# A change to a kernel

A Trainium2 kernel in raw Bass for eight cores. Each change is traced through the code before it is run; then its result is given, and at the end why.

## The inputs

From the reference program:

~~~python
kernel_name = 'mk_seq_preln_d1_jaxref_2048_dafc48'
def setup_inputs(seed: int = 0):
    np.random.seed(seed)
    _w = jnp.asarray
    def _L0_attn_setup():
        import jax, jax.numpy as jnp
        import numpy as np
        B, S, H = (8, 1024, 2048)
        NH, DK, DV = (16, 128, 128)
        EPS = 1e-05
        def _rms_norm(x, w):
            norm = jax.lax.rsqrt(jnp.mean(x * x, axis=-1, keepdims=True) + EPS)
            return x * norm * w
        key = jax.random.key(seed)
        ks = jax.random.split(key, 5)
        sc = 0.02
        return {'x': jax.random.normal(ks[0], (B, S, H), dtype=jnp.float32), 'Wq': jax.random.normal(ks[1], (H, NH * DK), dtype=jnp.float32) * sc, 'Wf': jax.random.normal(ks[2], (H, NH * DK), dtype=jnp.float32) * sc, 'Wi': jax.random.normal(ks[3], (H, H), dtype=jnp.float32) * sc, 'Wo': jax.random.normal(ks[4], (H, H), dtype=jnp.float32) * sc, 'g_weight': jnp.ones((H,), dtype=jnp.float32)}
    _L0_attn_in = _L0_attn_setup()
    def _L0_ffn_setup():
        import jax, jax.numpy as jnp
        import numpy as np
        B, S, D, FF, E = (4, 2048, 2048, 8192, 2)
        key = jax.random.key(seed)
        k0, k1, k2, k3, k4 = jax.random.split(key, 5)
        s = 0.02
        return {'hidden_states': jax.random.normal(k0, (B, S, D), jnp.float32), 'gate_w': jax.random.normal(k1, (E, D), jnp.float32) * s, 'w_gate': jax.random.normal(k2, (E, FF, D), jnp.float32) * s, 'w_up': jax.random.normal(k3, (E, FF, D), jnp.float32) * s, 'w_down': jax.random.normal(k4, (E, D, FF), jnp.float32) * s}
    _L0_ffn_in = _L0_ffn_setup()
    _d = {
        "L0_attn_x": _L0_attn_in["x"],
        "L0_attn_Wq": _L0_attn_in["Wq"],
        "L0_attn_Wf": _L0_attn_in["Wf"],
        "L0_attn_Wi": _L0_attn_in["Wi"],
        "L0_attn_Wo": _L0_attn_in["Wo"],
        "L0_attn_g_weight": _L0_attn_in["g_weight"],
        "L0_ffn_gate_w": _L0_ffn_in["gate_w"],
        "L0_ffn_w_gate": _L0_ffn_in["w_gate"],
        "L0_ffn_w_up": _L0_ffn_in["w_up"],
        "L0_ffn_w_down": _L0_ffn_in["w_down"],
    }
    _x0 = _d["L0_attn_x"]
    _d["L0_attn_x"] = jax.random.normal(jax.random.fold_in(jax.random.key(seed), 1), (8, 2048, 2048), dtype=_x0.dtype)
    del _x0
    return _d
~~~

## The kernel

This version passes the check below. Parts that the changes do not touch are left out, as marked.

~~~python
import math
import numpy as np
from contextlib import ExitStack
import concourse.bass as bass
import concourse.mybir as mybir
from concourse.bass_utils import run_bass_kernel_spmd
F32 = mybir.dt.float32
BF16 = mybir.dt.bfloat16
I32 = mybir.dt.int32
AF = mybir.ActivationFunctionType
ALU = mybir.AluOpType
H = 2048
NK = 16
NH = 16
DK = 128
FF = 8192
NF = FF // 128
NE = 2
EPS = 1e-5
# ... lines 20 to 32 stand in the diff
        if name == set_name:
            eng.add_instruction(mybir.InstLoadActFuncSet(
                name=nc.get_next_instruction_name(), act_func_set_id=idx, ins=[], outs=[]))
            return
    raise ValueError(set_name)
def build_program(T=2048, scratch_kind="Internal"):
    CH = T // 128
    NSL = T // 512
    assert T == 2048
    nc = bass.Bass("TRN2", target_bir_lowering=False)
    def dram(name, shape, dt=F32, kind="ExternalInput"):
        return nc.dram_tensor(name, shape, dt, kind=kind).ap()
# ... lines 45 to 53 left out
    crt = dram("crt", [128, 64])
    ctab = dram("ctab", [128, (NU + len(TILES)) * NU])
    tinit = dram("tinit", [2 * CAP, 2])
    czero = dram("czero", [128, H])
    gwt = dram("gwt", [128, NH])
    cones = dram("cones", [128, 128])
    cident = dram("cident", [128, 128])
    ctri = dram("ctri", [128, 256])
    cbias = dram("cbias", [128, 8])
    q_s = dram("q_s", [T // 128, 128, H], BF16, kind=scratch_kind)
    g_s = dram("g_s", [T // 128, 128, H], F32, kind=scratch_kind)
# ... lines 65 to 74 stand in the diff
        def sem(name):
            return E(nc.semaphore(name))
        onesb = E(nc.sbuf_tensor("onesb", [128, 128], BF16))
        onesf = E(nc.sbuf_tensor("onesf", [128, 128], F32))
        identb = E(nc.sbuf_tensor("identb", [128, 128], BF16))
        trif = E(nc.sbuf_tensor("trif", [128, 256], BF16))
# ... lines 81 to 83 left out
        crts = E(nc.sbuf_tensor("crts", [128, 64], F32))
        idxu = E(nc.sbuf_tensor("idxu", [128, NU], I32))
# ... lines 86 to 90 left out
        def barrier():
            with nc.Block() as blk:
                tgt = bar_n[0] + 5
                def mk(e):
                    e.drain()
# ... lines 96 to 105 left out
        s_c2 = sem("s_c2")
        s_pcg = sem("s_pcg")
# ... lines 108 to 119 left out
        with ExitStack() as ph01:
# ... lines 121 to 125 left out
            with ExitStack() as ph:
                Ep = ph.enter_context
                xsq = [Ep(nc.sbuf_tensor(f"xsq{i}", [128, T], BF16)) for i in range(2)]
                t0a = Ep(nc.sbuf_tensor("t0a", [128, T], F32))
                t0b = Ep(nc.sbuf_tensor("t0b", [128, T], F32))
                ssum = [Ep(nc.psum_tensor(f"ssum{i}", [128, 512], F32)) for i in range(NSL)]
                ssq = [Ep(nc.psum_tensor(f"ssq{i}", [128, 512], F32)) for i in range(NSL)]
                blk = Ep(nc.Block())
                @blk.gpsimd
                def _(g):
                    g.dma_start(out=onesb[:], in_=cones).then_inc(s_cst, 16)
                    g.dma_start(out=identb[:], in_=cident).then_inc(s_cst, 16)
                    g.dma_start(out=trif[:], in_=ctri).then_inc(s_cst, 16)
                    for k in range(NK):
                        g.dma_start(out=xb[:, k * T:(k + 1) * T], in_=x_fm[k]).then_inc(s_x0, 16)
# ... lines 141 to 147 stand in the diff
                    sy.dma_start(out=gwtile[:], in_=gwt).then_inc(s_cpl, 16)
                    sy.dma_start(out=cbt[:], in_=cbias).then_inc(s_cpl, 16)
# ... lines 150 to 158 stand in the diff
                    s_.wait_ge(s_x0, 16 * NK)
                    for k in range(NK):
                        if k >= 2:
# ... lines 162 to 164 left out
                    for ns in range(NSL):
# ... lines 166 to 168 left out
                        s_.drain()
                        s_.activation(rrep[:, sl], t0a[:, sl], AF.Exp, scale=-0.5).then_inc(s_r0, 1)
                @blk.tensor
                def _(t):
                    t.wait_ge(s_cst, 48)
                    t.wait_ge(s_x0, 16 * NK)
                    for k in range(NK):
                        t.wait_ge(s_sq, k + 1)
                        for ns in range(NSL):
# ... lines 178 to 180 left out
                            mm = t.matmul(ssq[ns][:], onesb[:], xsq[k % 2][:, sl],
                                          start=(k == 0), stop=(k == NK - 1))
                        mm.then_inc(s_mst, 1)
                @blk.vector
                def _(v):
                    for ns in range(NSL):
                        v.wait_ge(s_mst, NK)
                        sl = slice(ns * 512, (ns + 1) * 512)
                        v.tensor_scalar(mrep[:, sl], ssum[ns][:], 1.0 / H, None, ALU.mult)
                        v.drain()
                        v.tensor_tensor(t0a[:, sl], mrep[:, sl], mrep[:, sl], ALU.mult)
                        v.drain()
                        v.scalar_tensor_tensor(t0b[:, sl], ssq[ns][:], 1.0 / H, t0a[:, sl],
                                               ALU.mult, ALU.subtract).then_inc(s_v0, 1)
            NT = T // 512
            with ExitStack() as ph:
# ... lines 197 to 204 left out
                pp = [Ep(nc.psum_tensor(f"pp{i}", [128, 512], F32)) for i in range(6)]
# ... lines 206 to 235 left out
                def _(v):
                    v.wait_ge(s_r0, NSL)
                    for k in range(NK):
                        xk = xb[:, k * T:(k + 1) * T]
                        v.tensor_tensor(t1a[:], xk, mrep[:], ALU.subtract)
                        v.drain()
                        v.tensor_tensor(xk, t1a[:], rrep[:], ALU.mult).then_inc(s_ln1, 1)
                        v.drain()
                    nf = 0
                    for gi, (mat, hidx, dd, nt) in enumerate(groups):
# ... lines 246 to 250 left out
                        v.drain()
                        v.scalar_tensor_tensor(stf[gi % 3][:], e_td[:], 0.5, e_tc[gi % 3][:],
                                               ALU.mult, ALU.subtract).then_inc(s_ev2, 1)
                        v.drain()
# ... lines 255 to 268 left out
                def _(t):
                    for gi, (mat, hidx, dd, nt) in enumerate(groups):
                        if gi == 2:
                            t.wait_ge(s_ln1, NK)
                        if gi == 0 or groups[gi - 1][1] != hidx:
                            t.wait_ge(s_wh[hidx % 2], 16 * NK * (hidx // 2 + 1))
# ... lines 275 to 277 left out
                        if mat < 2:
                            dlo = (dd % 8) * 128
                            for k in range(NK):
                                if gi < 2:
                                    t.wait_ge(s_ln1, k + 1)
                                mm = t.matmul(pp[gi % 6][:],
# ... lines 284 to 286 left out
                        else:
                            for k in range(NK):
                                mm = t.matmul(pp[gi % 6][:],
# ... lines 290 to 292 left out
                        mm.then_inc(s_mmP, 1)
# ... lines 294 to 303 left out
                def _(s_):
                    s_.preload_act_table(AF.Silu)
                    for gi, (mat, hidx, dd, nt) in enumerate(groups):
# ... lines 307 to 311 left out
                        if mat == 0:
                            s_.activation(stq[gi % 3][:], pp[gi % 6][:], AF.Silu).then_inc(s_evP, 1)
                        elif mat == 1:
                            s_.activation(e_ta[gi % 3][:], pp[gi % 6][:], AF.Abs)
                            s_.drain()
                            s_.activation(e_tb[gi % 3][:], e_ta[gi % 3][:], AF.Exp, scale=-1.0)
                            s_.drain()
# ... lines 319 to 322 left out
                            s_.drain()
# ... lines 324 to 369 left out
        with ExitStack() as ph:
# ... lines 371 to 437 left out
            def _(s_):
                _preload_set(nc, s_, "natural_log_exp_and_others")
                for ci in range(CH):
# ... lines 441 to 446 left out
                    s_.drain()
                    s_.activation(e1t[:], AA[ci % 2][:], AF.Exp, scale=1.0, bias=bcol(2))
                    s_.drain()
# ... lines 450 to 470 left out
            def _(v):
# ... lines 472 to 474 left out
                v.drain()
                v.engine_nop().then_inc(s_pz, 1)
                for ci in range(CH):
# ... lines 478 to 485 left out
                    v.drain()
# ... lines 487 to 496 left out
                    v.tensor_tensor(qe[:], qsl[:, cc * H:(cc + 1) * H],
                                    e1t[:], ALU.mult).then_inc(s_ke, 1)
                    for pr in range(NH // 2):
                        v.wait_ge(s_s1, 8 * ci + pr + 1)
                        v.tensor_tensor(ssb[:, pr * 256:(pr + 1) * 256], sp[pr % 2][:], trif[:],
                                        ALU.mult).then_inc(s_m1, 1)
# ... lines 503 to 506 left out
                    for hd in range(NH):
                        v.wait_ge(s_s4, 8 * ci + hd // 2 + 1)
                        v.scalar_tensor_tensor(hsl(hst, hd), hsl(hst, hd), ecC[:, hd:hd + 1],
                                               hp[(hd // 2) % 2][:, (hd % 2) * 128:(hd % 2 + 1) * 128],
                                               ALU.mult, ALU.add).then_inc(s_h4, 1)
# ... lines 512 to 584 left out
        with ExitStack() as ph:
# ... lines 586 to 589 left out
            osq = Ep(nc.sbuf_tensor("osq", [128, NH * 512], BF16))
# ... lines 591 to 608 left out
            selb = Ep(nc.sbuf_tensor("selb", [128, CH], BF16))
            cntb = Ep(nc.sbuf_tensor("cntb", [128, CH + 1], BF16))
# ... lines 611 to 617 left out
            oneh = Ep(nc.sbuf_tensor("oneh", [128, NU], F32))
            utab = Ep(nc.sbuf_tensor("utab", [128, NU + len(TILES)], F32))
            pw = [Ep(nc.psum_tensor(f"pw{i}", [128, 512], F32)) for i in range(6)]
            pst = Ep(nc.psum_tensor("pst", [128, CH], F32))
            prk = Ep(nc.psum_tensor("prk", [128, CH + 1], F32))
            blk = Ep(nc.Block())
            @blk.gpsimd
# ... lines 625 to 631 stand in the diff
                        out=tab_d, out_offset=bass.IndirectOffsetOnAxis(ap=posi[:, i:i + 1], axis=0),
                        in_=tokw[:, 2 * i:2 * i + 2], in_offset=None).then_inc(s_tab, 16)
                g.wait_ge(s_tab, 16 * CH)
# ... lines 635 to 671 left out
            def _(s_):
# ... lines 673 to 686 left out
                for i in range(CH):
                    if i % 4 == 0:
                        s_.wait_ge(s_ssq, i // 4 + 1)
                        s_.activation(lnr[:, i:i + 4], pst[:, i:i + 4], AF.Ln, scale=1.0 / H, bias=bcol(0))
                        s_.drain()
# ... lines 692 to 694 left out
                    s_.drain()
# ... lines 696 to 706 left out
            def _(v):
                def rank_to_row(i):
                    v.wait_ge(s_rk, i + 1)
                    v.tensor_tensor(pa[:, i:i + 1], crts[:, i:i + 1], prk[:, i:i + 1], ALU.subtract)
                    v.drain()
                    v.scalar_tensor_tensor(pb[:, i:i + 1], prk[:, i:i + 1], -1.0, pa[:, i:i + 1],
                                           ALU.add, ALU.subtract)
                    v.drain()
                    v.scalar_tensor_tensor(posi[:, i:i + 1], pb[:, i:i + 1], self_[:, i:i + 1],
                                           pa[:, i:i + 1], ALU.mult, ALU.add).then_inc(s_pos, 1)
                v.wait_ge(s_gd, 48)
                v.tensor_tensor(gdt[:], gdt[:], xt[2][:], ALU.subtract)
# ... lines 719 to 725 stand in the diff
                    v.wait_ge(s_r3, i // 4 + 1)
                    v.wait_ge(s_xt[i % 3], 16 * (i // 3 + 1))
                    for db in range(4):
                        v.wait_ge(s_mm3, 4 * i + db + 1)
                        xs_ = x1[:, db * 512:(db + 1) * 512]
                        v.scalar_tensor_tensor(xs_, pw[(4 * i + db) % 6][:], r3t[:, c], xs_,
                                               ALU.mult, ALU.add).then_inc(s_ev3, 1)
                    v.drain()
                    for db in range(4):
                        v.bn_stats(st6[i % 2][:, db * 6:(db + 1) * 6], x1[:, db * 512:(db + 1) * 512])
                    v.drain()
# ... lines 737 to 739 left out
                    v.drain()
# ... lines 741 to 743 left out
                    v.scalar_tensor_tensor(nbt[:, c], mv[i % 2][:, 0:1], -1.0, rlt[:, c],
                                           ALU.mult, ALU.mult).then_inc(s_nb, 1)
                    v.drain()
                    v.tensor_tensor(ndc[:, c], t1c[:, c], rlt[:, c], ALU.mult)
                    v.drain()
                    v.scalar_tensor_tensor(abc_[:, c], ndc[:, c], -1.0, ndc[:, c],
                                           ALU.mult, ALU.max).then_inc(s_nd, 1)
                    v.tensor_single_scalar(self_[:, c], ndc[:, c], 0.0, ALU.is_le)
                    v.tensor_single_scalar(selb[:, c], ndc[:, c], 0.0, ALU.is_le)
                    v.drain()
                    v.tensor_tensor(cntb[:, i + 1:i + 2], cntb[:, c], selb[:, c],
                                    ALU.add).then_inc(s_sel, 1)
# ... lines 756 to 759 left out
                    v.drain()
                    v.reciprocal(tokw[:, 2 * i + 1:2 * i + 2], exc[:, c])
                    v.drain()
# ... lines 763 to 765 left out
                v.drain()
                v.tensor_scalar(thr[:], crts[:, 16:16 + CH], n0t[:, 0:1], None, ALU.is_lt)
                v.drain()
                v.tensor_reduce(p0t[:], thr[:], mybir.AxisListType.X, ALU.add)
                v.drain()
                v.tensor_scalar(oneh[:], crts[:, 32:32 + NU], p0t[:, 0:1], None, ALU.is_equal)
                v.drain()
                ct3 = ctabs[:].rearrange("p (c j) -> p c j", j=NU)
                for c in range(NU + len(TILES)):
                    v.tensor_tensor(ct3[:, c, :], ct3[:, c, :], oneh[:], ALU.mult)
# ... lines 776 to 784 stand in the diff
                def rank(i):
                    t.wait_ge(s_sel, i + 1)
                    if i >= 1:
                        t.wait_ge(s_pos, i)
                    mm = t.matmul(prk[:, i:i + 1], trif[:, 0:128], selb[:, i:i + 1],
                                  start=True, stop=(i == 0))
                    if i >= 1:
                        mm = t.matmul(prk[:, i:i + 1], onesb[:], cntb[:, i:i + 1],
                                      start=False, stop=True)
                    mm.then_inc(s_rk, 1)
                t.wait_ge(s_wo, 16 * NK)
                for i in range(CH):
                    s = i // 4
                    tc = (i % 4) * 128
                    if i % 4 == 0:
# ... lines 800 to 802 left out
                        for j in range(4):
                            for hd in range(NH):
                                c0 = hd * 512 + j * 128
                                mm = t.matmul(pst[:, i + j:i + j + 1], osq[:, c0:c0 + 128],
                                              onesb[:, 0:1], start=(hd == 0), stop=(hd == NH - 1))
                        mm.then_inc(s_ssq, 1)
                    for db in range(4):
# ... lines 810 to 812 left out
                        for k in range(NK):
                            mm = t.matmul(pw[gd % 6][:],
# ... lines 815 to 817 left out
                        mm.then_inc(s_mm3, 1)
# ... lines 819 to 825 left out
        s_tg = [sem("s_tg0"), sem("s_tg1")]
        s_idx = sem("s_idx")
# ... lines 828 to 830 left out
        s_ws = [sem(f"s_ws{i}") for i in range(NSLOT)]
        s_mg = sem("s_mg")
        s_mu = sem("s_mu")
        s_sil = sem("s_sil")
# ... lines 835 to 850 stand in the diff
                        out.append((f, tl, off, w, q == 0, q == len(subs[TILES[tl]]) - 1))
                        off += w
            return out
# ... lines 854 to 919 stand in the diff
                    u = gunits[gi][j]
                    if q >= 2:
                        g.wait_ge(s_tp, 2 * (q - 1))
                    g.indirect_dma_start(
                        out=xg[q % 2][:], out_offset=None, in_=xln_d,
# ... lines 925 to 931 stand in the diff
                    g.indirect_dma_start(
# ... lines 933 to 1000 stand in the diff
                n_tp = [0]
                def fill_xs(j):
                    for hf in range(2):
                        s_.wait_ge(s_tp, n_tp[0] + 1)
                        n_tp[0] += 1
                        dst = xs[:].rearrange("p (k t) -> p k t", k=NK)[
                            :, hf * 8:(hf + 1) * 8, j * 128:(j + 1) * 128]
                        s_.copy(dst, tpv[hf].rearrange("p (k t) -> p k t", k=8)).then_inc(s_xs, 1)
                for j in range(n_a):
# ... lines 1010 to 1060 stand in the diff
                    for hf in range(2):
                        if q >= 1:
                            t.wait_ge(s_xs, 2 * q + hf - 1)
                        for k in range(8):
                            kk = hf * 8 + k
                            mm = t.transpose(tpv[hf][:, k * 128:(k + 1) * 128],
                                             xg[q % 2][:, kk * 128:(kk + 1) * 128], identb[:])
                        mm.then_inc(s_tp, 1)
# ... lines 1069 to 1123 stand in the diff
            e = 0 if bits >> i & 1 else 1
            tab[p0, NU + i] = e
            for _ in range(size):
                tab[p0, u] = nxt[e]
# ... lines 1128 to 1130 left out
def _layout_inputs(L0_attn_x, L0_attn_Wq, L0_attn_Wf, L0_attn_Wi, L0_attn_Wo,
# ... lines 1132 to 1140 left out
    wall[:, :NF, :, :H] = w_gate.reshape(NE, NF, 128, NK, 128).transpose(0, 1, 4, 3, 2).reshape(
        NE, NF, 128, H)
    wall[:, :NF, :, H:] = w_up.reshape(NE, NF, 128, NK, 128).transpose(0, 1, 4, 3, 2).reshape(
        NE, NF, 128, H)
    wall[:, NF:] = w_down.reshape(NE, 4, 512, 8, 8, 128).transpose(0, 1, 3, 5, 4, 2).reshape(
        NE, 32, 128, 2 * H)
    tok = np.arange(T, dtype=np.float32).reshape(T // 128, 128).T
    ctokw = np.zeros((128, T // 128, 2), np.float32)
    ctokw[:, :, 0] = tok
    crt = np.zeros((128, 64), np.float32)
# ... lines 1151 to 1159 stand in the diff
        "wi": kslab(L0_attn_Wi),
        "wo": kslab(L0_attn_Wo),
        "wall": wall,
        "grep": np.ascontiguousarray(np.broadcast_to(gate_w.reshape(NE, 1, H), (NE, 128, H))),
        "ctokw": ctokw.reshape(128, -1),
        "crt": crt,
        "ctab": np.ascontiguousarray(np.broadcast_to(_unit_table().T.reshape(1, -1), (128, (NU + len(TILES)) * NU))),
        "tinit": tinit,
        "czero": np.zeros((128, H), np.float32),
# ... lines 1169 to 1171 left out
        "ctri": np.tile(np.triu(np.ones((128, 128), np.float32)), (1, 2)),
        "cbias": np.tile(np.array([EPS, 1.0, SH + LNC, -SH, SH, 0.0, 0.0, 0.0],
# ... lines 1174 to 1180 left out
        in_maps.append(dict(shared, x_fm=xf, x_tm=xb))
# ... lines 1182 to 1185 left out
    T = L0_attn_x.shape[1]
# ... lines 1187 to 1195 left out
    return np.stack(outs, axis=0)
~~~

## The check

Each version is built for the chip and then run in the instruction-level simulator with its race detector on. The run must end, and the outputs must be finite and agree with the reference within bounds. A version can fail by a data race, a semaphore race, a deadlock, NaN or inf, wrong values, a read of memory that it has not written, or a refusal by the build. The simulator fills memory that was never written with NaN and refuses most reads of bytes that still belong to an earlier tile.

## Change 1, to the kernel above

~~~diff
--- before.py
+++ after.py
@@ -20,13 +20,15 @@
 SH = 50.0
 LNC = math.log(1.0 / math.sqrt(DK))
 ACL = -135.0
-TILES = (6, 5, 3, 2, 1)
-GROUPS = ((0,), (1, 4), (2, 3))
+TILES = (8, 2, 4, 4)
+GROUPS = ((2, 3), (0, 1))
 NU = sum(TILES)
 CAP = NU * 128
 NBLK = 96
-NSLOT = 7
-NSEG = 6
+NSLOT = 6
+FC = 8
+NCH = NF // FC
+PD = CAP - 2048
 def _preload_set(nc, eng, set_name):
     from concourse.hw_specs import get_activation_tables
     for idx, name in enumerate(get_activation_tables(nc.m.arch).keys()):
@@ -65,10 +67,10 @@
     k_s = dram("k_s", [T // 128, 128, H], BF16, kind=scratch_kind)
     v_s = dram("v_s", [T // 128, 128, H], BF16, kind=scratch_kind)
     o_s = dram("o_s", [NH, 128, T], BF16, kind=scratch_kind)
-    x1_d = dram("x1_d", [4 * (T + 128), 512], F32, kind=scratch_kind)
-    xln_d = dram("xln_d", [T + 128, H], BF16, kind=scratch_kind)
+    x1_d = dram("x1_d", [4 * (T + PD), 512], F32, kind=scratch_kind)
+    xln_d = dram("xln_d", [T + PD, H], BF16, kind=scratch_kind)
     tab_d = dram("tab_d", [2 * CAP, 2], F32, kind=scratch_kind)
-    out_s = dram("out_s", [4 * (T + 128), 512], F32, kind="ExternalOutput")
+    out_s = dram("out_s", [4 * (T + PD), 512], F32, kind="ExternalOutput")
     TOP = ExitStack()
     with TOP:
         E = TOP.enter_context
@@ -141,7 +143,8 @@
                     for k in range(NK):
                         g.dma_start(out=wbuf[0][:, k * 1024:(k + 1) * 1024],
                                     in_=wq[k][:, 0:1024]).then_inc(s_wh[0], 16)
-                    g.dma_start(out=xln_d[T:T + 128, :], in_=czero).then_inc(s_pcg, 16)
+                    for r in range(PD // 128):
+                        g.dma_start(out=xln_d[T + 128 * r:T + 128 * (r + 1), :], in_=czero).then_inc(s_pcg, 16)
                 @blk.sync
                 def _(sy):
                     sy.dma_start(out=onesf[:], in_=cones).then_inc(s_cpl, 16)
@@ -150,9 +153,9 @@
                     sy.dma_start(out=tokw[:], in_=ctokw).then_inc(s_c2, 16)
                     sy.dma_start(out=crts[:], in_=crt).then_inc(s_c2, 16)
                     sy.dma_start(out=tab_d, in_=tinit).then_inc(s_c2, 16)
-                    for c in range(4):
-                        sy.dma_start(out=x1_d[4 * T + 128 * c:4 * T + 128 * (c + 1), :],
-                                     in_=czero[:, c * 512:(c + 1) * 512]).then_inc(s_c2, 16)
+                    for r in range(PD // 128):
+                        sy.dma_start(out=x1_d[4 * T + 512 * r:4 * T + 512 * (r + 1), :].rearrange(
+                            "(p c) d -> p (c d)", c=4), in_=czero).then_inc(s_c2, 16)
                 @blk.scalar
                 def _(s_):
                     _preload_set(nc, s_, "natural_log_exp_and_others")
@@ -625,7 +628,7 @@
             def _(g):
                 for k in range(NK):
                     g.dma_start(out=wob[:, k * H:(k + 1) * H], in_=wo[k]).then_inc(s_wo, 16)
-                g.wait_ge(s_c2, 16 * 7)
+                g.wait_ge(s_c2, 16 * (3 + PD // 128))
                 for i in range(CH):
                     g.wait_ge(s_pos, i + 1)
                     g.indirect_dma_start(
@@ -719,7 +722,7 @@
                 v.memset(cntb[:, 0:1], 0.0)
                 v.drain()
                 v.tensor_reduce(gsum[:], gdt[:], mybir.AxisListType.X, ALU.add)
-                v.wait_ge(s_c2, 16 * 7)
+                v.wait_ge(s_c2, 16 * (3 + PD // 128))
                 for i in range(CH):
                     x1 = xt[i % 3]
                     c = slice(i, i + 1)
@@ -776,9 +779,9 @@
                 v.drain()
                 v.tensor_reduce(utab[:], ct3, mybir.AxisListType.X, ALU.add)
                 v.drain()
-                v.tensor_scalar(idxu[:], utab[:, 0:NU], crts[:, 49:50], None, ALU.add)
+                v.tensor_scalar(idxu[:], utab[:, 0:NU], crts[:, 60:61], None, ALU.add)
                 v.tensor_scalar(idxw[:], utab[:, NU:NU + len(TILES)], float(NBLK * 128),
-                                crts[:, 49:50], ALU.mult, ALU.add)
+                                crts[:, 60:61], ALU.mult, ALU.add)
                 v.drain()
             @blk.tensor
             def _(t):
@@ -835,16 +838,17 @@
         s_hm = sem("s_hm")
         s_my = sem("s_my")
         s_ye = sem("s_ye")
-        s_sg = [sem(f"s_sg{i}") for i in range(NSEG)]
-        s_sc = [sem(f"s_sc{i}") for i in range(NSEG)]
         ubase = [sum(TILES[:i]) for i in range(len(TILES))]
-        subs = {6: (3, 3), 5: (3, 2), 3: (3,), 2: (2,), 1: (1,)}
+        subs = {8: (4, 4), 7: (4, 3), 6: (3, 3), 5: (3, 2), 4: (4,), 3: (3,), 2: (2,), 1: (1,)}
         gunits = [[ubase[tl] + j for tl in grp for j in range(TILES[tl])] for grp in GROUPS]
         usl = max(len(g) for g in gunits)
         n_a = len(gunits[0])
+        s_yg = [sem(f"s_yg{j}") for j in range(usl)]
+        s_sc = [sem(f"s_sc{j}") for j in range(usl)]
+        ulead = [sum(len(gunits[j]) for j in range(gi)) for gi in range(len(GROUPS) + 1)]
         def gate_steps(gi):
             out = []
-            for f in range(NF):
+            for f in range(FC):
                 off = 0
                 for tl in GROUPS[gi]:
                     for q, w in enumerate(subs[TILES[tl]]):
@@ -854,66 +858,58 @@
         def down_steps(gi):
             out = []
             for db in range(4):
-                for cb in range(8):
-                    off = 0
-                    for tl in GROUPS[gi]:
-                        out.append((db, cb, tl, off, TILES[tl]))
-                        off += TILES[tl]
+                off = 0
+                for tl in GROUPS[gi]:
+                    out.append((db, tl, off, TILES[tl]))
+                    off += TILES[tl]
             return out
         gsteps = [gate_steps(gi) for gi in range(len(GROUPS))]
         dsteps = [down_steps(gi) for gi in range(len(GROUPS))]
-        gbase = [sum(len(gsteps[j]) for j in range(gi)) for gi in range(len(GROUPS) + 1)]
-        ybase = [sum(32 * len(gunits[j]) for j in range(gi)) for gi in range(len(GROUPS) + 1)]
-        ebase = [sum(4 * len(gunits[j]) for j in range(gi)) for gi in range(len(GROUPS) + 1)]
-        ulead = [sum(len(gunits[j]) for j in range(gi)) for gi in range(len(GROUPS) + 1)]
         stream = []
         freed = []
+        n = 0
+        y = 0
         for gi in range(len(GROUPS)):
-            n = gbase[gi]
-            for (f, tl, off, w, first, last) in gsteps[gi]:
-                n += 1
-                if first:
-                    stream.append((gi, 0, tl, f))
-                if last:
-                    freed.append((0, n))
-            n = ybase[gi]
-            for (db, cb, tl, off, size) in dsteps[gi]:
-                n += size
-                stream.append((gi, 1, tl, NF + db * 8 + cb))
-                freed.append((1, n))
+            for ch in range(NCH):
+                for (f, tl, off, w, first, last) in gsteps[gi]:
+                    n += 1
+                    if first:
+                        stream.append((gi, ch, 0, tl, ch * FC + f))
+                    if last:
+                        freed.append((0, n))
+                for (db, tl, off, size) in dsteps[gi]:
+                    y += size
+                    stream.append((gi, ch, 1, tl, NF + db * 8 + ch))
+                    freed.append((1, y))
         tp_at = {}
         for gi in range(1, len(GROUPS)):
             n_st = len(dsteps[gi - 1])
             for j in range(len(gunits[gi])):
-                tp_at[(gi - 1, 3 + (j * (n_st - 8)) // len(gunits[gi]))] = (gi, j)
+                tp_at.setdefault((gi - 1, (j * n_st) // len(gunits[gi])), []).append((gi, j))
         with ExitStack() as ph:
             Ep = ph.enter_context
             xs = Ep(nc.sbuf_tensor("xs", [128, NK * usl * 128], BF16))
-            hb = Ep(nc.sbuf_tensor("hb", [128, NF * usl * 128], BF16))
+            hb = Ep(nc.sbuf_tensor("hb", [128, FC * usl * 128], BF16))
+            yac = [Ep(nc.sbuf_tensor(f"yac{i}", [128, H], F32)) for i in range(usl)]
             wsl = [Ep(nc.sbuf_tensor(f"wsl{i}", [128, 2 * H], BF16)) for i in range(NSLOT)]
-            seg = [Ep(nc.sbuf_tensor(f"seg{i}", [128, 512], F32)) for i in range(NSEG)]
             xg = [Ep(nc.sbuf_tensor(f"xg{i}", [128, H], BF16)) for i in range(2)]
-            tmp4 = [Ep(nc.sbuf_tensor(f"tmp4{i}", [128, 384], BF16)) for i in range(2)]
+            tmp4 = [Ep(nc.sbuf_tensor(f"tmp4{i}", [128, 512], BF16)) for i in range(2)]
             tabu = Ep(nc.sbuf_tensor("tabu", [128, 2 * NU], F32))
             idxt = Ep(nc.sbuf_tensor("idxt", [128, NU], I32))
             idx4 = Ep(nc.sbuf_tensor("idx4", [128, NU], I32))
-            ps = [Ep(nc.psum_tensor(f"ps{i}", [128, 512], F32)) for i in range(2, 8)]
-            pst_ = [Ep(nc.psum_tensor(f"pstb{i}", [128, 512], F32)) for i in range(2)]
+            pg = [Ep(nc.psum_tensor(f"pg{i}", [128, 512], F32)) for i in range(2)]
+            pu = [Ep(nc.psum_tensor(f"pu{i}", [128, 512], F32)) for i in range(2)]
+            py = [Ep(nc.psum_tensor(f"py{i}", [128, 512], F32)) for i in range(4)]
             blk = Ep(nc.Block())
-            tpv = [pst_[i][:].bitcast(BF16) for i in range(2)]
-            def seg_ops(gi):
-                return [(gi, db, j) for db in range(4) for j in range(len(gunits[gi]))]
-            segs = [x for gi in range(len(GROUPS)) for x in seg_ops(gi)]
+            tpv = [pg[i][:].bitcast(BF16) for i in range(2)]
             @blk.gpsimd
             def _(g):
                 n_xg = [0]
-                n_sg = [0]
-                n_sc = [0]
                 def table_rows(u):
                     g.indirect_dma_start(
                         out=tabu[:, 2 * u:2 * u + 2], out_offset=None, in_=tab_d,
                         in_offset=bass.IndirectOffsetOnAxis(ap=idxu[:, u:u + 1], axis=0)
-                    ).then_inc(s_tg[0 if u < n_a else 1], 16)
+                    ).then_inc(s_tg[0 if u in gunits[0] else 1], 16)
                 def gather_rows(gi, j):
                     q = n_xg[0]
                     n_xg[0] += 1
@@ -925,7 +921,7 @@
                         in_offset=bass.IndirectOffsetOnAxis(ap=idxt[:, u:u + 1], axis=0)
                     ).then_inc(s_xg[q % 2], 16)
                 def gather_weights(n):
-                    gi, kind, tl, blkno = stream[n]
+                    gi, ch, kind, tl, blkno = stream[n]
                     if n >= NSLOT:
                         k2, c2 = freed[n - NSLOT]
                         g.wait_ge(s_mu if k2 == 0 else s_my, c2)
@@ -933,68 +929,73 @@
                         out=wsl[n % NSLOT][:], out_offset=None, in_=wall.rearrange("e b p c -> (e b p) c"),
                         in_offset=bass.IndirectOffsetOnAxis(ap=idxw[:, tl:tl + 1], axis=0),
                         element_offset=blkno * 128 * 2 * H).then_inc(s_ws[n % NSLOT], 16)
-                def gather_seg(gi, db):
-                    for j in range(len(gunits[gi])):
-                        q = n_sg[0]
-                        n_sg[0] += 1
-                        u = gunits[gi][j]
-                        if q >= NSEG:
-                            g.wait_ge(s_sc[q % NSEG], 16 * (q // NSEG))
-                        g.indirect_dma_start(
-                            out=seg[q % NSEG][:], out_offset=None, in_=x1_d,
-                            in_offset=bass.IndirectOffsetOnAxis(ap=idx4[:, u:u + 1], axis=0),
-                            element_offset=db * 512).then_inc(s_sg[q % NSEG], 16)
-                def scatter_seg(gi, db):
-                    for j in range(len(gunits[gi])):
-                        q = n_sc[0]
-                        n_sc[0] += 1
-                        u = gunits[gi][j]
-                        g.wait_ge(s_ye, q + 1)
-                        g.indirect_dma_start(
-                            out=out_s, out_offset=bass.IndirectOffsetOnAxis(ap=idx4[:, u:u + 1], axis=0),
-                            in_=seg[q % NSEG][:], in_offset=None,
-                            element_offset=db * 512).then_inc(s_sc[q % NSEG], 16)
-                for u in range(n_a):
+                def gather_y(gi, j):
+                    u = gunits[gi][j]
+                    held = sum(j < len(gg) for gg in gunits[:gi])
+                    if held >= 1:
+                        g.wait_ge(s_sc[j], 64 * held)
+                    g.indirect_dma_start(
+                        out=yac[j][:], out_offset=None,
+                        in_=x1_d.rearrange("(t c) d -> t (c d)", c=4),
+                        in_offset=bass.IndirectOffsetOnAxis(ap=idxt[:, u:u + 1], axis=0)
+                    ).then_inc(s_yg[j], 16)
+                def scatter_y(gi, db, j):
+                    u = gunits[gi][j]
+                    nu = len(gunits[gi])
+                    g.wait_ge(s_ye, 4 * NCH * ulead[gi] + (NCH - 1) * 4 * nu + db * nu + j + 1)
+                    g.indirect_dma_start(
+                        out=out_s, out_offset=bass.IndirectOffsetOnAxis(ap=idx4[:, u:u + 1], axis=0),
+                        in_=yac[j][:, db * 512:(db + 1) * 512], in_offset=None,
+                        element_offset=db * 512).then_inc(s_sc[j], 16)
+                for u in gunits[0]:
                     table_rows(u)
-                g.wait_ge(s_pcg, 16)
+                g.wait_ge(s_pcg, 16 * (PD // 128))
                 gather_weights(0)
                 gather_weights(1)
                 g.wait_ge(s_idx, 1)
                 for j in range(n_a):
                     gather_rows(0, j)
-                for u in range(n_a, NU):
-                    table_rows(u)
+                for u in range(NU):
+                    if u not in gunits[0]:
+                        table_rows(u)
                 for n in range(2, NSLOT):
                     gather_weights(n)
-                n = 0
-                pend = None
+                nb = NSLOT
                 for gi in range(len(GROUPS)):
-                    ng = NF * len(GROUPS[gi])
-                    for loc in range(ng):
-                        if n >= NSLOT:
-                            gather_weights(n)
-                        n += 1
-                        if loc == 8 and pend is not None:
-                            scatter_seg(*pend)
-                            pend = None
-                    per = 8 * len(GROUPS[gi])
-                    if gi == 0:
-                        g.wait_ge(s_idx, 2)
-                    for loc in range(len(dsteps[gi])):
-                        if n >= NSLOT:
-                            gather_weights(n)
-                        n += 1
-                        db = loc // per
-                        if loc % per == min(per - 1, 8):
-                            if pend is not None:
-                                scatter_seg(*pend)
-                            gather_seg(gi, db)
-                            pend = (gi, db)
-                        if (gi, loc) in tp_at:
-                            gather_rows(*tp_at[(gi, loc)])
-                scatter_seg(*pend)
-                for q in range(NSEG):
-                    g.wait_ge(s_sc[q], 16 * len(range(q, len(segs), NSEG)))
+                    nu = len(gunits[gi])
+                    ng = FC * len(GROUPS[gi])
+                    nd = len(dsteps[gi])
+                    for ch in range(NCH):
+                        for loc in range(ng + nd):
+                            if nb < len(stream):
+                                gather_weights(nb)
+                            nb += 1
+                            if ch == 0 and gi == 0 and loc < nu:
+                                gather_y(0, loc)
+                            if ch == 0 and gi >= 1:
+                                pnd = len(dsteps[gi - 1])
+                                per = pnd // 4
+                                pu_ = len(gunits[gi - 1])
+                                if loc % per == per - 1 and loc // per < 3:
+                                    for j in range(pu_):
+                                        scatter_y(gi - 1, 1 + loc // per, j)
+                                if 3 * per <= loc < 3 * per + nu:
+                                    gather_y(gi, loc - 3 * per)
+                            if ch == NCH - 1 and gi + 1 < len(GROUPS):
+                                if loc >= ng and (gi, loc - ng) in tp_at:
+                                    for a in tp_at[(gi, loc - ng)]:
+                                        gather_rows(*a)
+                                if gi == 0 and loc == ng - 1:
+                                    g.wait_ge(s_idx, 2)
+                                if loc == ng + nd - 1:
+                                    for j in range(nu):
+                                        scatter_y(gi, 0, j)
+                gl = len(GROUPS) - 1
+                for db in range(4):
+                    for j in range(len(gunits[gl])):
+                        scatter_y(gl, db, j)
+                for j in range(usl):
+                    g.wait_ge(s_sc[j], 64 * sum(j < len(gg) for gg in gunits))
             @blk.scalar
             def _(s_):
                 _preload_set(nc, s_, "silu_and_others")
@@ -1010,51 +1011,58 @@
                     fill_xs(j)
                 n = 0
                 for gi in range(len(GROUPS)):
-                    for (f, tl, off, w, first, last) in gsteps[gi]:
-                        s_.wait_ge(s_mg, n + 1)
-                        if n >= 2:
-                            s_.wait_ge(s_hm, n - 1)
-                        s_.activation(tmp4[n % 2][:, 0:w * 128], pst_[n % 2][:, 0:w * 128],
-                                      AF.Silu).then_inc(s_sil, 1)
-                        n += 1
+                    for ch in range(NCH):
+                        for (f, tl, off, w, first, last) in gsteps[gi]:
+                            s_.wait_ge(s_mg, n + 1)
+                            if n >= 2:
+                                s_.wait_ge(s_hm, n - 1)
+                            s_.activation(tmp4[n % 2][:, 0:w * 128], pg[n % 2][:, 0:w * 128],
+                                          AF.Silu).then_inc(s_sil, 1)
+                            n += 1
                     for loc in range(len(dsteps[gi])):
-                        if (gi, loc) in tp_at:
-                            fill_xs(tp_at[(gi, loc)][1])
+                        for a in tp_at.get((gi, loc), []):
+                            fill_xs(a[1])
             @blk.vector
             def _(v):
                 tv = tabu[:].rearrange("p (u c) -> p u c", c=2)
-                for part, (lo, hi) in enumerate(((0, n_a), (n_a, NU))):
-                    v.wait_ge(s_tg[part], 16 * (hi - lo))
+                v.wait_ge(s_tg[0], 16 * n_a)
+                for tl in GROUPS[0]:
+                    lo, hi = ubase[tl], ubase[tl] + TILES[tl]
                     v.tensor_copy(idxt[:, lo:hi], tv[:, lo:hi, 0])
                     v.tensor_single_scalar(idx4[:, lo:hi], tv[:, lo:hi, 0], 4.0, ALU.mult)
-                    v.drain()
-                    v.engine_nop().then_inc(s_idx, 1)
+                v.drain()
+                v.engine_nop().then_inc(s_idx, 1)
+                v.wait_ge(s_tg[1], 16 * (NU - n_a))
+                for grp in GROUPS[1:]:
+                    for tl in grp:
+                        lo, hi = ubase[tl], ubase[tl] + TILES[tl]
+                        v.tensor_copy(idxt[:, lo:hi], tv[:, lo:hi, 0])
+                        v.tensor_single_scalar(idx4[:, lo:hi], tv[:, lo:hi, 0], 4.0, ALU.mult)
+                v.drain()
+                v.engine_nop().then_inc(s_idx, 1)
                 n = 0
-                q = 0
+                y = 0
                 for gi in range(len(GROUPS)):
-                    for (f, tl, off, w, first, last) in gsteps[gi]:
-                        v.wait_ge(s_sil, n + 1)
-                        v.wait_ge(s_mu, n + 1)
-                        c0 = f * usl * 128 + off * 128
-                        v.tensor_tensor(hb[:, c0:c0 + w * 128], tmp4[n % 2][:, 0:w * 128],
-                                        ps[n % 2][:, 0:w * 128], ALU.mult).then_inc(s_hm, 1)
-                        n += 1
-                    y = ybase[gi]
-                    for (db, cb, tl, off, size) in dsteps[gi]:
-                        for j in range(size):
-                            y += 1
-                            if cb < 7:
-                                continue
-                            u = gunits[gi][off + j]
-                            v.wait_ge(s_my, y)
-                            v.wait_ge(s_sg[q % NSEG], 16 * (q // NSEG + 1))
-                            v.scalar_tensor_tensor(seg[q % NSEG][:], ps[off + j][:],
-                                                   tabu[:, 2 * u + 1:2 * u + 2], seg[q % NSEG][:],
-                                                   ALU.mult, ALU.add).then_inc(s_ye, 1)
-                            q += 1
+                    for ch in range(NCH):
+                        for (f, tl, off, w, first, last) in gsteps[gi]:
+                            v.wait_ge(s_sil, n + 1)
+                            v.wait_ge(s_mu, n + 1)
+                            c0 = f * usl * 128 + off * 128
+                            v.tensor_tensor(hb[:, c0:c0 + w * 128], tmp4[n % 2][:, 0:w * 128],
+                                            pu[n % 2][:, 0:w * 128], ALU.mult).then_inc(s_hm, 1)
+                            n += 1
+                        for (db, tl, off, size) in dsteps[gi]:
+                            for j in range(off, off + size):
+                                u = gunits[gi][j]
+                                v.wait_ge(s_my, y + 1)
+                                if ch == 0 and db == 0:
+                                    v.wait_ge(s_yg[j], 16 * sum(j < len(gg) for gg in gunits[:gi + 1]))
+                                yv = yac[j][:, db * 512:(db + 1) * 512]
+                                v.scalar_tensor_tensor(yv, py[y % 4][:], tabu[:, 2 * u + 1:2 * u + 2], yv,
+                                                       ALU.mult, ALU.add).then_inc(s_ye, 1)
+                                y += 1
             @blk.tensor
             def _(t):
-                n_tp = [0]
                 def turn(gi, j):
                     q = ulead[gi] + j
                     t.wait_ge(s_xg[q % 2], 16 * (q // 2 + 1))
@@ -1069,55 +1077,63 @@
                 for j in range(n_a):
                     turn(0, j)
                 n = 0
+                y = 0
                 slot = -1
                 for gi in range(len(GROUPS)):
                     t.wait_ge(s_xs, 2 * ulead[gi + 1])
-                    for loc, (f, tl, off, w, first, last) in enumerate(gsteps[gi]):
-                        if first:
+                    for ch in range(NCH):
+                        for (f, tl, off, w, first, last) in gsteps[gi]:
+                            if first:
+                                slot += 1
+                                t.wait_ge(s_ws[slot % NSLOT], 16 * (slot // NSLOT + 1))
+                            wt = wsl[slot % NSLOT]
+                            if n >= 2:
+                                t.wait_ge(s_sil, n - 1)
+                            for k in range(NK):
+                                c0 = k * usl * 128 + off * 128
+                                mm = t.matmul(pg[n % 2][:, 0:w * 128], wt[:, k * 128:(k + 1) * 128],
+                                              xs[:, c0:c0 + w * 128], start=(k == 0), stop=(k == NK - 1))
+                            mm.then_inc(s_mg, 1)
+                            if n >= 2:
+                                t.wait_ge(s_hm, n - 1)
+                            for k in range(NK):
+                                c0 = k * usl * 128 + off * 128
+                                mm = t.matmul(pu[n % 2][:, 0:w * 128], wt[:, H + k * 128:H + (k + 1) * 128],
+                                              xs[:, c0:c0 + w * 128], start=(k == 0), stop=(k == NK - 1))
+                            mm.then_inc(s_mu, 1)
+                            n += 1
+                        ns_f = len(gsteps[gi]) // FC
+                        for loc, (db, tl, off, size) in enumerate(dsteps[gi]):
                             slot += 1
                             t.wait_ge(s_ws[slot % NSLOT], 16 * (slot // NSLOT + 1))
-                        wt = wsl[slot % NSLOT]
-                        if n >= 2:
-                            t.wait_ge(s_sil, n - 1)
-                        for k in range(NK):
-                            c0 = k * usl * 128 + off * 128
-                            mm = t.matmul(pst_[n % 2][:, 0:w * 128], wt[:, k * 128:(k + 1) * 128],
-                                          xs[:, c0:c0 + w * 128], start=(k == 0), stop=(k == NK - 1))
-                        mm.then_inc(s_mg, 1)
-                        if n >= 2:
-                            t.wait_ge(s_hm, n - 1)
-                        if loc < 2 and gi >= 1:
-                            t.wait_ge(s_ye, ebase[gi])
-                        for k in range(NK):
-                            c0 = k * usl * 128 + off * 128
-                            mm = t.matmul(ps[n % 2][:, 0:w * 128], wt[:, H + k * 128:H + (k + 1) * 128],
-                                          xs[:, c0:c0 + w * 128], start=(k == 0), stop=(k == NK - 1))
-                        mm.then_inc(s_mu, 1)
-                        n += 1
-                    t.wait_ge(s_hm, n)
-                    for loc, (db, cb, tl, off, size) in enumerate(dsteps[gi]):
-                        slot += 1
-                        t.wait_ge(s_ws[slot % NSLOT], 16 * (slot // NSLOT + 1))
-                        wt = wsl[slot % NSLOT]
-                        nu = len(gunits[gi])
-                        for j in range(size):
-                            if cb == 0 and db >= 1:
-                                t.wait_ge(s_ye, ebase[gi] + (db - 1) * nu + off + j + 1)
-                            for c in range(8):
-                                h0 = (cb * 8 + c) * usl * 128 + (off + j) * 128
-                                mm = t.matmul(ps[off + j][:], hb[:, h0:h0 + 128],
-                                              wt[:, c * 512:(c + 1) * 512],
-                                              start=(cb == 0 and c == 0), stop=(cb == 7 and c == 7))
-                            mm.then_inc(s_my, 1)
-                        if (gi, loc) in tp_at:
-                            turn(*tp_at[(gi, loc)])
+                            wt = wsl[slot % NSLOT]
+                            for j in range(off, off + size):
+                                if y >= 4:
+                                    t.wait_ge(s_ye, y - 3)
+                                for c in range(FC):
+                                    if loc == 0 and j == off and c >= FC - 2:
+                                        t.wait_ge(s_hm, n - (FC - 1 - c) * ns_f)
+                                    h0 = c * usl * 128 + j * 128
+                                    if loc == 0 and j == off and c == 0:
+                                        t.wait_ge(s_hm, n - 2 * ns_f)
+                                    mm = t.matmul(py[y % 4][:], hb[:, h0:h0 + 128],
+                                                  wt[:, c * 512:(c + 1) * 512],
+                                                  start=(c == 0), stop=(c == FC - 1))
+                                mm.then_inc(s_my, 1)
+                                y += 1
+                            if ch == NCH - 1:
+                                for a in tp_at.get((gi, loc), []):
+                                    turn(*a)
     return nc
 def _unit_table():
     tab = np.zeros((NU, NU + len(TILES)), np.float32)
     for p0 in range(NU):
         for bits in range(1 << len(TILES)):
-            if sum(TILES[i] for i in range(len(TILES)) if bits >> i & 1) == p0:
+            held = sum(TILES[i] for i in range(len(TILES)) if bits >> i & 1)
+            if p0 <= held <= p0 + NU - 17:
                 break
+        else:
+            assert p0 > 16
         nxt = [0, CAP]
         u = 0
         for i, size in enumerate(TILES):
@@ -1151,9 +1167,10 @@
     crt[:, 0:16] = tok + CAP
     crt[:, 16:32] = 128.0 * np.arange(16)
     crt[:, 32:32 + NU] = np.arange(NU)
-    crt[:, 49] = np.arange(128)
+    crt[:, 60] = np.arange(128)
     tinit = np.zeros((2 * CAP, 2), np.float32)
-    tinit[:, 0] = T + np.arange(2 * CAP) % 128
+    tinit[:CAP, 0] = T + np.arange(CAP) % PD
+    tinit[CAP:, 0] = T + PD - 1 - np.arange(CAP) % PD
     shared = {
         "wq": kslab(L0_attn_Wq),
         "wf": kslab(L0_attn_Wf),
~~~

### Trace

1. Hunks in order.
   - Constants: TILES (8,2,4,4), GROUPS ((2,3),(0,1)), NU=18, CAP=2304, NSLOT 6, FC=8, NCH=8, PD=256.
   - DRAM: `x1_d`, `xln_d`, `out_s` padded by PD rows.
   - Pad fills: two DMAs on `s_pcg`, two on `s_c2`; the waits become 16*(3+2).
   - Partition index column of `crts` moves from 49 to 60.
   - Semaphores `s_yg[10]`, `s_sc[10]` replace `s_sg`, `s_sc`; stream, freed and `tp_at` are rebuilt per chunk.
   - SBUF: `hb` shrinks, `yac` replaces `seg`. PSUM: `pg`, `pu`, `py`.
   - Pool, Activation, Vector and PE loops are rewritten by chunk.
   - Host: `_unit_table`, `crt`, `tinit`.

2. Units. `ubase`=[0,8,10,14]. `gunits[0]` is units 10..17, so n_a=8; `gunits[1]` is units 0..9, so usl=10 and `ulead`=[0,8,18].

3. Does the unit table cover every split? `p0`=ceil(n0/128), 0..16. The subset sums of (8,2,4,4) are every even number from 0 to 18. `p0 <= held <= p0 + 1` always has a solution, even 17→18, so the `else` is not reached. Expert 1 needs at most 17-p0 units and receives 18-held >= 17-p0. Covered.

4. Do padding rows of two units scatter to one `out_s` row with nothing ordering them? held is even, so both experts' tables end at a multiple of 256. Expert 0 pads give T+(n0%256)..T+255. Expert 1 pads run from n1%256 to 255, reversed by `T + PD - 1 - ...`, giving T+0..T+(n0%256)-1. At n0%256=0, expert 0 has no pads and expert 1 has all 256. The sets are disjoint, and every pad row is written once. No two scatters share a row.

5. Pad sources. `czero` is [128,2048]. The `x1_d` view of 512 rows as "(p c) d -> p (c d)" is also [128,2048]; r=0,1 covers 1024 = 4*PD rows. `s_c2` gets three loads plus two, 80, and both printed waits ask 80. `s_pcg` gets 32, and Pool waits 32. Other waits on these in left-out lines cannot be seen. The padding rows of `xln_d` and `x1_d` are filled with zeros from `czero`, and the table weights of pads are zero, so pads stay finite.

6. Column 60: `crt` is 64 wide and `32:32+NU` now ends at 50, which would have overwritten old column 49. The host writes 60 and both readers use `crts[:, 60:61]`.

7. Space. Per-partition bytes: xs 40960, hb 20480, yac 81920, wsl 49152, xg 8192, tmp4 2048, tabu 144, idxt and idx4 144; sum 203040. The old phase formed the same way was 202512. Growth is 528 bytes against about 212992 usable; the printed persistent tensors are about 2 KiB. Some persistent tensors are left out, but growth is small. PSUM: 2+2+4 = 8 banks, exactly the eight that the Trainium skill's PSUM page gives.

8. Stream against PE. Group 0 has per chunk 16 gate blocks, then 8 down blocks. Group 1 has 24 gate steps (subs 4,4 and 2) but 16 blocks, since entries are pushed on `first` and freed on `last`. Still one for one in order. PE advances `slot` on `first` and on each down step. Down block `NF + db*8 + ch` holds FF rows (ch*8+c)*128 by the `w_down` reshape, matching gate blocks `ch*FC + f`. Slot reuse: weight p+6 waits `freed[p]`, with cumulative `s_mu` or `s_my`. Sound.

9. Is `hb` read before it is written? Group 0, first chunk: n=16, ns_f=2. At c=0 PE waits `s_hm` >= 12, covering f=0..5; at c=6 >= 14; at c=7 >= 16. Group 1 has ns_f=3 with the same cover. Is it overwritten early? Vector finishes every down step of the chunk, each after `s_my`, before it writes the next chunk's `hb`. Closed both ways.

10. Gate banks. `pg[n%2]` is rewritten after `s_sil` >= n-1, which includes step n-2; `pu` after `s_hm` >= n-1, as is `tmp4`. `py[y%4]` is rewritten after `s_ye` >= y-3, which covers y-4. No bank has two engines at once here.

11. Transposes use `pg` as `tpv`. The first group-1 turn comes after down loc 0 of chunk 7, hence after `s_hm` >= n, so every silu has read its bank. Within turns, `t.wait_ge(s_xs, 2 * q + hf - 1)` protects each half. Gates of group 1 wait `s_xs` >= 36, and 18*2 fills give 36. Fills overwrite `xs` only after transposes which follow all group-0 gate matmuls; PE matmuls complete in order.

12. Pool against PE for rows. `tp_at` places j=0..9 at locs 0,0,1,2,3,4,4,5,6,7. Gathering q=8,9 needs `s_tp` 14,16, already met. q=10 at loc 1 needs 18, given by the turn at loc 0. q=13,14 at loc 4 need 24,26, met by loc 3. No turn needed lies at the same loc or later. At iteration p Pool waits only for step p, which PE finishes before its turn. No cycle.

13. Start-up. Pool issues the 8 table reads, weights 0 and 1, then waits `s_idx` 1; Vector gives it after `s_tg[0]` >= 128. Row gathers need only PE turns and Activation fills. Then 10 more tables, meeting `s_tg[1]` >= 160. The other weights follow. Pool waits `s_idx` 2 at loc 15 of chunk 7. Nothing waits backward.

14. `yac` lifetimes. `gather_y(0, 0..7)` is issued in chunk 0 locs 0..7. Vector waits `s_yg[j]` 16 at db 0. In group 1 chunk 0, scatters of db 1,2,3 go at loc 1,3,5; db 0 went at the end of group 0. `gather_y(1, 0)` at loc 6 waits `s_sc[0]` >= 64, all four scatters. The last, j=9, is at loc 15, before Pool needs a down step freed. Vector's group-1 wait is 32 for j<8 and 16 for j=8,9. The scatter target for group 0 db 1 j 0 is 224+8+1=233, exactly that `s_ye` count. Final waits are 128 and 64, matching.

15. Does sharing `s_sc[j]` among four DMAs admit an early pass? The Trainium skill's DMA page warns that completions of two DMAs in flight can mix. Here every wait asks for the full sum of everything issued so far, so no mixture satisfies it early.

16. Does Vector read `yac` stale between chunks? There is no drain, and the Vector page says DRAIN does not make read-after-write safe. The op at y increments `s_ye`; PE waits for it before matmul y+4; Vector waits `s_my` for that matmul before op y+4. The next use is y+32 or y+40. Ordered by semaphores. A scatter of one 512-column slice and Vector's write to another touch different bytes.

17. Operands. `yac` gathers 2048-element rows by token through "(t c) d -> t (c d)"; the scatter uses 4*token rows of 512 with element offset db*512, as before. Vector takes one PSUM input, `py`; matmul output is at most 512 fp32. All legal. The arithmetic sums eight weighted partials onto x1 in fp32, equal to the reference apart from rounding.

18. Weighing: no fault stands in the printed lines. The riskiest new access is the re-gather into `yac[j]` for group 1, closed by `g.wait_ge(s_sc[j], 64 * held)`; the duplicate pad rows come next, closed by the reversed `tinit`. What remains open is left-out lines that might still hold old constants. The forecast is a pass.

Verdict before the run: it passes the check (chance of passing: 84 in 100).

### Result

The version passed the check. It also gave the right result on a Trainium2 chip.

## Why change 1 passed

A near version failed with a data race:

~~~text
RaceCondition: Single-core race (core 0)
WRITE(out_s) without proper synchronization with prior op WRITE(out_s) that updates s_sc8 to 16, but this WRITE only waited on s_sc8 >= 0. Both are SDMA packets (numbered per (queue, engine) ring, over the whole run, in the order their producers registered them): prior is packet #626 on SWDGE queue 0 (qPoolDynamic) engine 3; current is packet #627 on SWDGE queue 0 (qPoolDynamic) engine 3: same ring (engine 3), but no packet from #626 up to (not including) #627 carries DMB or WB, and a bit on the later packet itself orders nothing before it. Remedy: DMB or WB on the earlier packet (or one betwe [cut]
[cut]
~~~

From that version to this one (the hunks that bear on the fault; 5 others are left out):

~~~diff
--- before.py
+++ after.py
@@ -29,4 +29,5 @@
 FC = 8
 NCH = NF // FC
+PD = CAP - 2048
 def _preload_set(nc, eng, set_name):
     from concourse.hw_specs import get_activation_tables
@@ -67,8 +68,8 @@
     v_s = dram("v_s", [T // 128, 128, H], BF16, kind=scratch_kind)
     o_s = dram("o_s", [NH, 128, T], BF16, kind=scratch_kind)
-    x1_d = dram("x1_d", [4 * (T + 128), 512], F32, kind=scratch_kind)
-    xln_d = dram("xln_d", [T + 128, H], BF16, kind=scratch_kind)
+    x1_d = dram("x1_d", [4 * (T + PD), 512], F32, kind=scratch_kind)
+    xln_d = dram("xln_d", [T + PD, H], BF16, kind=scratch_kind)
     tab_d = dram("tab_d", [2 * CAP, 2], F32, kind=scratch_kind)
-    out_s = dram("out_s", [4 * (T + 128), 512], F32, kind="ExternalOutput")
+    out_s = dram("out_s", [4 * (T + PD), 512], F32, kind="ExternalOutput")
     TOP = ExitStack()
     with TOP:
@@ -1168,5 +1170,6 @@
     crt[:, 60] = np.arange(128)
     tinit = np.zeros((2 * CAP, 2), np.float32)
-    tinit[:, 0] = T + np.arange(2 * CAP) % 128
+    tinit[:CAP, 0] = T + np.arange(CAP) % PD
+    tinit[CAP:, 0] = T + PD - 1 - np.arange(CAP) % PD
     shared = {
         "wq": kslab(L0_attn_Wq),
~~~

The place most easily broken is the final scatter to `out_s`. Eighteen units hold 2304 entries for 2048 tokens, so there are always 256 padding entries, and each is scattered to a real row.

In the near version, `tinit[:, 0] = T + np.arange(2 * CAP) % 128` named only 128 padding rows. The 256 entries therefore share 128 rows, so some rows are scattered more than once, and within one group no scatter waits for an earlier one to land. The message shows this: a write of `out_s` after a write that updates `s_sc8`, having waited only on `s_sc8 >= 0`. The second is likely the next scatter, `j` = 9, because entries 128 apart in units 8 and 9 name the same row where both are padding. The message is cut before it names it.

The passing version sets `PD = CAP - 2048`, 256, and counts up for expert 0 and down for expert 1 (`T + PD - 1 - np.arange(CAP) % PD`). The subset sums of `TILES` are even, so each expert's table ends at a multiple of 256. Expert 0 takes rows from n0%256 to 255 and expert 1 takes 0 to n0%256-1; where n0 is a multiple of 256, expert 0 has no padding and expert 1 takes all 256. No row is written twice.

The rule is in the message, and the DMA page says that one ring does not order two DMAs.

The trace in hindsight. The forecast was right. Step 4 decided it: it asked whether two scatters share a padding row and closed this with the reversed `tinit`; its row ranges recount correctly. Step 6 has one direction wrong: the host writes column 49 after `32:32+NU`, so the partition index would have overwritten the last unit number and not the reverse; the collision is real, and column 60 avoids it. Recounts agree: 203040 bytes against 202512, `s_ye` 233, `s_xs` 36, the `tp_at` locations, and `s_hm` 12, 14, 16. Step 18 ranked the re-gather of `yac` first and the padding rows second; the near version failed on the padding rows. Steps 5 and 7 rested partly on left-out lines (other waits on `s_c2` and `s_pcg`, other persistent tensors); the passing build and run settle both doubts.

To carry over. When a change enlarges the padded capacity of an indirect scatter, count the padding entries against the distinct padding rows for every split between the experts. Where two unordered scatters can name one row, the write races even if its value does not matter.
